# A change to a kernel

A Trainium2 kernel in Tile for eight cores. Each change is traced through the code before it is run; then its result is given, and at the end why.

## The inputs

From the reference program:

~~~python
kernel_name = 'mk_decoder_postln_d1_seqx_r8_f606eb'
~~~

The reference program's inputs, by name, type and shape, before any split over the cores:

~~~text
x: bfloat16 [1, 1024, 128]
ctx_1024: bfloat16 [1, 6404, 128]
L0_attn_qkv_w: bfloat16 [128, 384]
L0_attn_qkv_b: bfloat16 [384]
L0_attn_proj_w: bfloat16 [128, 128]
L0_attn_proj_b: bfloat16 [128]
L0_ffn_gate_w: bfloat16 [8, 128]
L0_ffn_w13_weight: bfloat16 [8, 512, 128]
L0_ffn_w2_weight: bfloat16 [8, 128, 256]
~~~

## The kernel

This version passes the check below.

~~~python
from contextlib import ExitStack
import concourse.bass as bass
from concourse import mybir
from concourse.masks import make_identity
F32 = mybir.dt.float32
F32R = mybir.dt.float32r
F16 = mybir.dt.float16
BF16 = mybir.dt.bfloat16
AF = mybir.ActivationFunctionType
ALU = mybir.AluOpType
AX = mybir.AxisListType
ET = mybir.EngineType
PSUM = bass.MemoryType.PSUM
N = 1024
F = 6404
FM = 6400
NCH = 51
E = 8
SCALE = 8.0 ** -0.5
BETA = 0.89
def input_shard_spec():
    return {}
def kernel(tc, ins, outs):
    nc = tc.nc
    x, ctx = ins["x"], ins["ctx_1024"]
    out = outs[0]
    with (
        tc.tile_pool(name="const", bufs=1) as cp,
        tc.tile_pool(name="work", bufs=1) as wp,
        tc.tile_pool(name="pp", bufs=3) as pp,
        tc.tile_pool(name="gp", bufs=5) as gp,
        tc.tile_pool(name="po", bufs=2, space=PSUM) as po,
        tc.tile_pool(name="pm", bufs=2, space=PSUM) as pm,
        tc.manual_schedule(engines={ET.PE, ET.Activation, ET.DVE, ET.Pool}),
        ExitStack() as es,
    ):
        ps_cm = tc.tile_pool(name="ps", bufs=2, space=PSUM)
        ps = ps_cm.__enter__()
        def mtile(shape, dt=F32, name="m"):
            return pm.tile(shape, dt, name=name, tag="m")
        pid = nc.vector.partition_id()
        xT = cp.tile([128, 1, N], BF16, name="xT")
        nc.sync.dma_start_transpose(out=xT[:], in_=x[0])
        wqkv = cp.tile([128, 384], BF16, name="wqkv")
        nc.scalar.dma_start(out=wqkv[:], in_=ins["L0_attn_qkv_w"][:, :])
        bq = cp.tile([1, 384], BF16, name="bq")
        nc.scalar.dma_start(out=bq[:], in_=ins["L0_attn_qkv_b"][:].unsqueeze(0))
        wpj = cp.tile([128, 128], BF16, name="wpj")
        bp = cp.tile([1, 128], BF16, name="bp")
        bvc = cp.tile([128, 1], BF16, name="bvc")
        gw = cp.tile([128, 8], BF16, name="gw")
        ctxT = cp.tile([128, 1, NCH * 128], BF16, name="ctxT")
        ctxb = cp.tile([128, NCH, 128], BF16, name="ctxb")
        w13T = cp.tile([128, 1, E * 512], BF16, name="w13T")
        w2T = cp.tile([128, 2, E * 128], BF16, name="w2T")
        nc.sync.dma_start_transpose(out=ctxT[:, :, 0:FM], in_=ctx[0, 0:FM])
        nc.sync.dma_start(out=wpj[:], in_=ins["L0_attn_proj_w"][:, :])
        nc.sync.dma_start(out=bp[:], in_=ins["L0_attn_proj_b"][:].unsqueeze(0))
        nc.sync.dma_start(out=bvc[:], in_=ins["L0_attn_qkv_b"][256:384].unsqueeze(1))
        for k in range(5):
            nc.sync.dma_start(
                out=ctxb[:, 10 * k:10 * k + 10, :],
                in_=ctx[0, 1280 * k:1280 * (k + 1)].rearrange("(c p) h -> p c h", p=128),
            )
        idf = cp.tile([128, 128], F32, name="idf")
        make_identity(nc, idf[:])
        tiny = cp.tile([1, 2], F32, name="tiny")
        nc.vector.memset(tiny[:], 0.0)
        warm = cp.tile([128, 256], BF16, name="warm")
        nc.vector.memset(warm[:], 0.0)
        v3 = wp.tile([128, 8, 16, 32], BF16, name="v3")
        nc.gpsimd.memset(v3[:, :, :, 16:32], 1.0)
        nc.scalar.activation(tiny[:, 0:1], tiny[:, 1:2], AF.Exp)
        wt = ps.tile([128, 2, 512], F32, name="wt", tag="s")
        for k in range(13):
            nc.tensor.matmul(wt[:, 0, 0:256], lhsT=warm[:, 0:128], rhs=warm[:, 0:256], start=True, stop=True)
        dirs = cp.tile([128, 2, 8], F32, name="dirs")
        dtmp = [dirs[:, 0], cp.tile([128, 8], F32, name="dt0")[:], cp.tile([128, 8], F32, name="dt1")[:], dirs[:, 1]]
        nc.vector.tensor_reduce(out=dirs[:, 0], in_=idf[:].rearrange("p (g d) -> p d g", d=8), axis=AX.X, op=ALU.add)
        g16 = cp.tile([128, 16], F32, name="g16")
        nc.vector.tensor_reduce(out=g16[:], in_=idf[:].rearrange("p (g d) -> p g d", d=8), axis=AX.X, op=ALU.add)
        for b in range(3):
            a = dtmp[b].rearrange("p (x s y) -> p x s y", s=2, y=1 << b)
            r = dtmp[b + 1].rearrange("p (x s y) -> p x s y", s=2, y=1 << b)
            nc.gpsimd.tensor_add(r[:, :, 0], a[:, :, 0], a[:, :, 1])
            nc.gpsimd.tensor_sub(r[:, :, 1], a[:, :, 0], a[:, :, 1])
        nc.gpsimd.tensor_scalar(dirs[:, 1], dirs[:, 1], 8.0 ** -0.5, None, ALU.mult)
        hb = cp.tile([128, 2, 4, 16], F32, name="hb")
        g4 = g16[:].rearrange("p (t l i) -> p t l i", t=2, l=2)
        dflat = dirs[:].rearrange("p s m -> p (s m)")
        for t in range(2):
            nc.gpsimd.tensor_mul(hb[:, t], dflat.unsqueeze(1).to_broadcast([128, 4, 16]),
                                 g4[:, t, 0, :].unsqueeze(2).to_broadcast([128, 4, 16]))
        lmk = cp.tile([128, 1], F32, name="lmk")
        nc.vector.tensor_reduce(out=lmk[:], in_=g4[:, :, 1, :], axis=AX.XY, op=ALU.add)
        m4 = cp.tile([128, 4], F32, name="m4")
        nc.vector.tensor_reduce(out=m4[:], in_=g4.rearrange("p t l i -> p i t l"), axis=AX.XY, op=ALU.add)
        nml = cp.tile([128, 1], F32, name="nml")
        nc.vector.tensor_scalar_mul(nml[:], lmk[:], -1.0)
        m0 = cp.tile([128, 1], F32, name="m0")
        nc.vector.tensor_scalar(m0[:], lmk[:], -1.0, 1.0, ALU.mult, ALU.add)
        g8 = cp.tile([128, 8], F32, name="g8")
        nc.vector.tensor_reduce(out=g8[:], in_=idf[:].rearrange("p (g m) -> p g m", m=16), axis=AX.X, op=ALU.add)
        bc = cp.tile([128, 2, 2, 4, 8], BF16, name="bc")
        nc.vector.memset(bc[:], 0.0)
        nc.vector.tensor_scalar_mul(bc[:, :, 1, :, 0], g8[:].rearrange("p (t i) -> p t i", t=2), -BETA / 128.0)
        m4f = cp.tile([128, 4, 128], BF16, name="m4f")
        nc.vector.tensor_copy(m4f[:], m4[:].unsqueeze(2).to_broadcast([128, 4, 128]))
        ones = cp.tile([1, 128], BF16, name="ones")
        nc.vector.memset(ones[:], 1.0)
        wq0 = cp.tile([128, 4, 2, 32], BF16, name="wq0")
        nc.vector.memset(wq0[:, :, 1, :], 0.0)
        bq0 = cp.tile([1, 4, 2, 32], BF16, name="bq0")
        nc.vector.memset(bq0[:], 0.0)
        ni0 = cp.tile([128, 128], BF16, name="ni0")
        nc.vector.tensor_scalar(ni0[:], idf[:], m0[:], -1.0, ALU.mult, ALU.mult)
        wk2 = cp.tile([128, 4, 2, 32], BF16, name="wk2")
        wq2 = cp.tile([128, 4, 2, 32], BF16, name="wq2")
        bq2 = cp.tile([1, 4, 2, 32], BF16, name="bq2")
        wq_v = wqkv[:, 0:128].rearrange("p (a c) -> p a c", a=4)
        wk_v = wqkv[:, 128:256].rearrange("p (a c) -> p a c", a=4)
        bq_v = bq[:, 0:128].rearrange("p (a c) -> p a c", a=4)
        for l in range(2):
            nc.vector.tensor_copy(wk2[:, :, l, :], wk_v)
            nc.vector.tensor_copy(wq2[:, :, l, :], wq_v)
            nc.scalar.copy(bq2[:, :, l, :], bq_v)
        nc.scalar.copy(bq0[:, :, 0, :], bq_v)
        def fl(t):
            return t[:].rearrange("p (u t) l c -> p u (t l c)", u=2)
        wk2f, wq2f, wq0f, bq2f, bq0f = fl(wk2), fl(wq2), fl(wq0), fl(bq2), fl(bq0)
        xo = cp.tile([128, 128], BF16, name="xo")
        nc.vector.tensor_copy(xo[:], xT[:, 0, :].rearrange("p (t r) -> p t r", r=8)[:, :, bass.ds(pid, 1)].rearrange("p t r -> p (t r)"))
        nc.vector.tensor_copy(wq0[:, :, 0, :], wq_v)
        onef = cp.tile([128, 128], F32, name="onef")
        mhalf = cp.tile([128, 1], F32, name="mhalf")
        idb = cp.tile([128, 128], BF16, name="idb")
        def late_constants():
            nc.gpsimd.memset(ctxb[:, 50, :], 0.0)
            nc.gpsimd.memset(ctxT[:, 0, FM:], 0.0)
            nc.gpsimd.memset(mhalf[:], -0.5)
            nc.gpsimd.memset(onef[:], 1.0)
            nc.gpsimd.tensor_copy(idb[:], idf[:])
            nc.sync.dma_start(out=ctxb[0:4, 50, :], in_=ctx[0, FM:F])
            with nc.allow_non_contiguous_dma(reason="four columns"):
                nc.sync.dma_start(out=ctxT[:, 0, FM:F], in_=ctx[0, FM:F].rearrange("a b -> b a"))
                nc.sync.dma_start(out=gw[:], in_=ins["L0_ffn_gate_w"][:, :].rearrange("e h -> h e"))
            nc.sync.dma_start_transpose(out=w13T[:], in_=ins["L0_ffn_w13_weight"].rearrange("e i h -> (e i) h"))
            nc.sync.dma_start_transpose(out=w2T[:], in_=ins["L0_ffn_w2_weight"].rearrange("e h i -> (e h) i"))
        kk = wp.tile([128, 2, N], BF16, name="kk")
        kk2 = wp.tile([128, 2, N], BF16, name="kk2")
        qq1 = wp.tile([128, 2, 4, 128], BF16, name="qq1")
        qq2 = wp.tile([128, 2, 4, 128], BF16, name="qq2")
        qh = [wp.tile([128, 128], BF16, name=f"qh{u}") for u in range(2)]
        aq = [wp.tile([128, 128], BF16, name=f"aq{u}") for u in range(2)]
        qz = [wp.tile([128, 128], BF16, name=f"qz{u}") for u in range(2)]
        wc = [wp.tile([128, 128], BF16, name=f"wc{u}") for u in range(2)]
        ma = [wp.tile([128, 1], F32, name=f"ma{u}") for u in range(2)]
        bcf = bc[:].rearrange("p t l i d -> p (t l i d)")
        hbf = hb[:].rearrange("p t i m -> p (t i m)")
        def kproj_mm(u, lo, hi):
            kp = mtile([128, hi - lo], name="kp")
            nc.tensor.matmul(kp[:], lhsT=wk2f[:, u, :], rhs=xT[:, 0, lo:hi], start=True, stop=True)
            return kp
        def khigh(kp, n, eng):
            kh = pp.tile([128, 512], BF16, name="kh")
            if eng is nc.scalar:
                nc.scalar.copy(kh[:, 0:n], kp[:])
            else:
                nc.vector.tensor_copy(kh[:, 0:n], kp[:])
            return kh
        def ksplit(u, lo, hi, kp, kh):
            n = hi - lo
            nc.vector.scalar_tensor_tensor(
                out=kk[:, u, lo:hi], in0=kh[:, 0:n], scalar=nml[:], in1=kp[:], op0=ALU.mult, op1=ALU.add)
            nc.gpsimd.tensor_scalar(kk2[:, u, lo:hi], kh[:, 0:n], m0[:], lmk[:], ALU.mult, ALU.add)
        def kproj(u, lo, hi):
            kp = kproj_mm(u, lo, hi)
            ksplit(u, lo, hi, kp, khigh(kp, hi - lo, nc.vector))
        def kscale(u, kp):
            nc.vector.tensor_reduce(out=ma[u][:], in_=kp[:], axis=AX.X, op=ALU.add, apply_absolute_value=True)
            nc.vector.tensor_scalar(wc[u][:], hbf, ma[u][:], None, ALU.mult)
        def vproj(b):
            vp = mtile([128, 4, 128], name="vp")
            for k in range(4):
                c = 4 * b + k
                nc.tensor.matmul(vp[:, k, :], lhsT=xT[:, 0, 128 * c:128 * (c + 1)], rhs=wqkv[:, 256:384], start=True, stop=True)
            vv = vp[:].rearrange("p c (h d) -> p c h d", d=8)
            sl = slice(4 * b, 4 * b + 4)
            nc.vector.tensor_copy(v3[:, sl, :, 0:8], vv)
            nc.vector.tensor_sub(v3[:, sl, :, 8:16], vv, v3[:, sl, :, 0:8])
        def qproj(u, pool):
            pq = pool.tile([128, 128], F32, name="pq", tag="o" if pool is po else "m")
            nc.tensor.matmul(pq[:], lhsT=wq2f[:, u, :], rhs=xo[:], start=True, stop=False)
            nc.tensor.matmul(pq[:], lhsT=bq2f[:, u, :], rhs=ones[:], start=False, stop=True)
            return pq
        def qsize(u, pool):
            hq = pool.tile([128, 128], F32, name="hq", tag="o" if pool is po else "m")
            nc.tensor.matmul(hq[:], lhsT=wc[u][:], rhs=qh[u][:], start=True, stop=True)
            nc.scalar.activation(aq[u][:], hq[:], AF.Abs)
        def zmat(u, pool):
            z = pool.tile([128, 128], F32, name="z", tag="o" if pool is po else "m")
            nc.tensor.matmul(z[:], lhsT=wq0f[:, u, :], rhs=xo[:], start=True, stop=False)
            nc.tensor.matmul(z[:], lhsT=bq0f[:, u, :], rhs=ones[:], start=False, stop=False)
            nc.tensor.matmul(z[:], lhsT=ni0[:], rhs=qh[u][:], start=False, stop=False)
            nc.tensor.matmul(z[:], lhsT=bcf, rhs=aq[u][:], start=False, stop=True)
            return z
        def expand(dst, src, u):
            nc.vector.tensor_mul(dst[:, u], src[u][:].unsqueeze(1).to_broadcast([128, 4, 128]), m4f[:])
        def S_half(s, u, c, w):
            a, b = ((kk, qq1), (kk2, qq2))[w]
            for t in range(2):
                nc.tensor.matmul(
                    s[:, t, :], lhsT=a[64 * t:64 * t + 64, u, 128 * c:128 * c + 128],
                    rhs=b[64 * t:64 * t + 64, u].rearrange("p i q -> p (i q)"),
                    start=(w == 0), stop=(w == 1))
        def S(u, c):
            s = ps.tile([128, 2, 512], F32, name="s", tag="s")
            S_half(s, u, c, 0)
            S_half(s, u, c, 1)
            return s
        def EXP(s):
            p = pp.tile([128, 2, 512], F16, name="p")
            nc.scalar.activation(p[:], s[:], AF.Exp, scale=SCALE)
            return p
        ops = [None, None]
        def PV(u, c, p):
            if c == 0:
                ops[u] = po.tile([128, 2, 128], F32, name="op", tag="o")
            for t in range(2):
                for i in range(4):
                    nc.tensor.matmul(
                        ops[u][32 * i:32 * i + 32, t, :], lhsT=v3[:, c, 8 * u + 4 * t + i, :],
                        rhs=p[:, t, 128 * i:128 * i + 128],
                        start=(c == 0 and t == 0), stop=(c == 7 and t == 1), skip_group_check=True)
        o = wp.tile([128, 128], F32, name="o")
        def epilogue(u):
            raw = [pp.tile([128, 128], F32, name=f"raw{t}") for t in range(2)]
            tp = mtile([128, 8, 32], name="tp")
            for t in range(2):
                nc.vector.tensor_copy(raw[t][:], ops[u][:, t])
                nc.tensor.transpose(tp[:, 4 * t:4 * t + 4, :], raw[t][:], idf[:])
            if u == 1:
                warm_up(2)
            rd = wp.tile([128, 8], F32, name=f"rd{u}")
            nc.vector.reciprocal(rd[:], tp[:, :, 16])
            t1 = pp.tile([128, 8, 8], F32, name="t1")
            nc.vector.tensor_reduce(out=t1[:], in_=tp[:, :, 0:16].rearrange("p h (s d) -> p h d s", s=2), axis=AX.X, op=ALU.add)
            nc.vector.tensor_mul(o[:, 64 * u:64 * u + 64].rearrange("p (h d) -> p h d", d=8), t1[:],
                                 rd[:].unsqueeze(2).to_broadcast([128, 8, 8]))
        spool = [ps, 1024]
        def warm_up(n):
            wt = spool[0].tile([128, spool[1]], F32, name="wt", tag="s")
            for k in range(n):
                nc.tensor.matmul(wt[:, 0:256], lhsT=warm[:, 0:128], rhs=warm[:, 0:256], start=True, stop=True)
        kp0 = kproj_mm(0, 0, 128)
        pq0 = qproj(0, po)
        kscale(0, kp0)
        kh0 = khigh(kp0, 128, nc.scalar)
        nc.scalar.copy(qh[0][:], pq0[:])
        ksplit(0, 0, 128, kp0, kh0)
        late_constants()
        qsize(0, pm)
        z0 = zmat(0, po)
        expand(qq1, qh, 0)
        nc.scalar.copy(qz[0][:], z0[:])
        kp0 = kproj_mm(0, 128, 512)
        kh0 = khigh(kp0, 384, nc.scalar)
        s_of, p_of = {}, {}
        s_of[0] = ps.tile([128, 2, 512], F32, name="s", tag="s")
        S_half(s_of[0], 0, 0, 0)
        expand(qq2, qz, 0)
        S_half(s_of[0], 0, 0, 1)
        ksplit(0, 128, 512, kp0, kh0)
        vproj(0)
        s_of[1] = S(0, 1)
        def q1():
            pq1 = qproj(1, pm)
            nc.scalar.copy(qh[1][:], pq1[:])
        def k1a():
            kp = kproj_mm(1, 0, 128)
            kh = khigh(kp, 128, nc.vector)
            kscale(1, kp)
            ksplit(1, 0, 128, kp, kh)
        def k1b():
            qsize(1, pm)
        def k1c():
            z1 = zmat(1, pm)
            nc.vector.tensor_copy(qz[1][:], z1[:])
        cs = wp.tile([128, 8], F32, name="cs")
        cjk = wp.tile([128, 1408], BF16, name="cjk")
        def cmax(k):
            nc.vector.tensor_reduce(out=cs[:, k:k + 1], in_=ctxb[:, 10 * k:10 * k + 10, :].rearrange("p c h -> p (c h)"),
                                    axis=AX.X, op=ALU.max, apply_absolute_value=True)
        def csquare():
            nc.scalar.activation(cjk[:], ctxb[:, 40:NCH, :].rearrange("p c h -> p (c h)"), AF.Square, accum_out=cs[:, 4:5])
        def cbound():
            c4 = wp.tile([128, 4], F32, name="c4")
            nc.vector.tensor_mul(c4[:], cs[:, 0:4], cs[:, 0:4])
            nc.vector.tensor_reduce(out=cs[:, 5:6], in_=c4[:], axis=AX.X, op=ALU.max)
            nc.vector.scalar_tensor_tensor(out=cs[:, 6:7], in0=cs[:, 5:6], scalar=128.0, in1=cs[:, 4:5], op0=ALU.mult, op1=ALU.add)
        units = [(u, c) for u in range(2) for c in range(8)]
        side = {
            0: lambda: kproj(0, 512, 1024),
            1: lambda: q1(),
            2: lambda: vproj(1),
            3: lambda: k1a(),
            4: lambda: (k1b(), expand(qq1, qh, 1)),
            5: lambda: (k1c(), kproj(1, 128, 512)),
            6: lambda: (expand(qq2, qz, 1), kproj(1, 512, 1024)),
            8: lambda: cmax(0),
            9: lambda: epilogue(0),
            10: lambda: cmax(1),
            11: lambda: cmax(2),
            12: lambda: cmax(3),
        }
        for n in range(16):
            p_of[n] = EXP(s_of[n])
            if n + 1 >= 2 and n + 1 < 16:
                s_of[n + 1] = S(*units[n + 1])
            if n >= 1:
                PV(*units[n - 1], p_of[n - 1])
            if n in side:
                side[n]()
        bvb = wp.tile([128, 128], BF16, name="bvb")
        nc.gpsimd.tensor_copy(bvb[:], bvc[:].to_broadcast([128, 128]))
        gwf = wp.tile([128, 8], F32, name="gwf")
        nc.gpsimd.tensor_copy(gwf[:], gw[:])
        PV(*units[15], p_of[15])
        csquare()
        warm_up(2)
        epilogue(1)
        y = po.tile([128, 128], F32, name="y", tag="o")
        nc.tensor.matmul(y[:], lhsT=xo[:], rhs=idb[:], start=True, stop=False)
        nc.tensor.matmul(y[:], lhsT=bvb[:], rhs=wpj[:], start=False, stop=False)
        nc.tensor.matmul(y[:], lhsT=ones[:], rhs=bp[:], start=False, stop=False)
        warm_up(3)
        nc.scalar.activation(tiny[:, 0:1], tiny[:, 1:2], AF.Gelu_apprx_tanh)
        oT = mtile([128, 128], name="oT")
        nc.tensor.transpose(oT[:], o[:], idf[:])
        warm_up(3)
        oh = wp.tile([128, 128], BF16, name="oh")
        ol = wp.tile([128, 128], BF16, name="ol")
        cbound()
        nc.scalar.copy(oh[:], oT[:])
        nc.vector.tensor_sub(ol[:], oT[:], oh[:])
        nc.tensor.matmul(y[:], lhsT=oh[:], rhs=wpj[:], start=False, stop=False)
        nc.tensor.matmul(y[:], lhsT=ol[:], rhs=wpj[:], start=False, stop=True)
        ca = mtile([128, 1], name="ca")
        nc.tensor.matmul(ca[:], lhsT=onef[:], rhs=cs[:, 6:7], start=True, stop=True)
        warm_up(11)
        ps_cm.__exit__(None, None, None)
        px = es.enter_context(tc.tile_pool(name="px", bufs=4, space=PSUM))
        spool[:] = [px, 512]
        def layernorm(src, dst, between=None):
            st = pp.tile([128, 6], F32, name="st")
            nc.vector.bn_stats(st[:], src)
            mv = pp.tile([128, 2], F32, name="mv")
            nc.vector.bn_aggr(mv[:], st[:])
            ve = pp.tile([128, 1], F32, name="ve")
            nc.vector.tensor_scalar_add(ve[:], mv[:, 1:2], 1e-5)
            rs = pp.tile([128, 1], F32, name="rs")
            nc.gpsimd.tensor_tensor(rs[:], ve[:], mhalf[:], ALU.pow)
            xc = pp.tile([128, 128], F32, name="xc")
            nc.vector.tensor_scalar_sub(xc[:], src, mv[:, 0:1])
            if between is not None:
                between()
            nc.vector.tensor_scalar_mul(dst, xc[:], rs[:])
        al = wp.tile([128, 1], F32, name="al")
        ia = wp.tile([128, 1], F32, name="ia")
        def hscale():
            ci = wp.tile([128, 1], F32, name="ci")
            nc.vector.tensor_scalar_max(ci[:], ca[:], 1e-30)
            nc.vector.reciprocal(ci[:], ci[:])
            nc.vector.tensor_scalar(al[:], ci[:], 450.0, 1.0, ALU.mult, ALU.min)
            nc.vector.reciprocal(ia[:], al[:])
        x1 = wp.tile([128, 128], F32, name="x1")
        layernorm(y[:], x1[:])
        x1T = mtile([128, 128], name="x1T")
        nc.tensor.transpose(x1T[:], x1[:], idf[:])
        xh = wp.tile([128, 128], BF16, name="xh")
        xl = wp.tile([128, 128], BF16, name="xl")
        warm_up(2)
        nc.scalar.copy(xh[:], x1T[:])
        nc.vector.tensor_sub(xl[:], x1T[:], xh[:])
        hscale()
        acc = po.tile([128, 128], F32, name="acc", tag="o")
        nu = (NCH + 3) // 4
        def S2(k):
            n = min(4, NCH - 4 * k)
            s = px.tile([128, 4, 128], F32, name="s2", tag="s")
            order = ([(w, j) for w in range(2) for j in range(n)] if k == 0
                     else [(w, j) for j in range(n) for w in range(2)])
            for w, j in order:
                c = 4 * k + j
                nc.tensor.matmul(s[:, j, :], lhsT=ctxT[:, 0, 128 * c:128 * c + 128], rhs=(xh, xl)[w][:],
                                 start=(w == 0 and (j == 0 or k > 0)), stop=(w == 1), skip_group_check=(k == 0))
            return s
        def GH(k, s):
            n = min(4, NCH - 4 * k)
            g = gp.tile([128, 4, 128], F32, name="g")
            nc.scalar.activation(g[:, 0:n], s[:, 0:n], AF.Gelu_apprx_tanh)
            h = gp.tile([128, 4, 128], F16, name="h")
            nc.vector.scalar_tensor_tensor(out=h[:, 0:n], in0=s[:, 0:n], scalar=al[:], in1=g[:, 0:n],
                                           op0=ALU.mult, op1=ALU.mult)
            return h
        def AV(k, h):
            n = min(4, NCH - 4 * k)
            for j in range(n):
                c = 4 * k + j
                nc.tensor.matmul(acc[:], lhsT=h[:, j, :], rhs=ctxb[:, c, :], start=(c == 0), stop=(c == NCH - 1))
        hk = {}
        for k in range(nu + 3):
            if k < nu:
                hk[k] = GH(k, S2(k))
            if k >= 3:
                AV(k - 3, hk[k - 3])
        nc.scalar.activation(tiny[:, 0:1], tiny[:, 1:2], AF.Silu)
        y2 = wp.tile([128, 128], F32, name="y2")
        warm_up(14)
        nc.vector.scalar_tensor_tensor(out=y2[:], in0=acc[:], scalar=ia[:], in1=x1[:], op0=ALU.mult, op1=ALU.add)
        x2 = wp.tile([128, 128], F32, name="x2")
        layernorm(y2[:], x2[:])
        ev = wp.tile([128, 8, 128], BF16, name="ev")
        with tc.collective(replica_groups=[list(range(8))], shared_outs=[ev[:]], sems=1) as cc:
            (recv,) = cc.sems
            x2T = mtile([128, 128], name="x2T")
            nc.tensor.transpose(x2T[:], x2[:], idf[:])
            warm_up(2)
            x2b = wp.tile([128, 128], BF16, name="x2b")
            x2f = wp.tile([128, 128], F32, name="x2f")
            nc.scalar.copy(x2b[:], x2T[:])
            nc.vector.tensor_copy(x2f[:], x2T[:])
            gus, sis, acs, oes, tes = {}, {}, {}, {}, {}
            def GU(e):
                gus[e] = px.tile([128, 4, 128], F32, name="gu", tag="s")
                for j in range(4):
                    col = e * 512 + 128 * j
                    nc.tensor.matmul(gus[e][:, j, :], lhsT=w13T[:, 0, col:col + 128], rhs=x2b[:], start=True, stop=True)
            def SILU(e):
                sis[e] = gp.tile([128, 2, 128], F32, name="si")
                nc.scalar.activation(sis[e][:], gus[e][:, 0:2, :], AF.Silu)
            def MUL(e):
                acs[e] = gp.tile([128, 2, 128], BF16, name="ac")
                nc.vector.tensor_mul(acs[e][:], gus[e][:, 2:4, :], sis[e][:])
            def OE(e):
                if e % 2 == 0:
                    oe = po.tile([128, 2, 128], F32, name="oe", tag="o")
                    oes[e], oes[e + 1] = oe[:, 0], oe[:, 1]
                for j in range(2):
                    nc.tensor.matmul(oes[e], lhsT=acs[e][:, j, :], rhs=w2T[:, j, 128 * e:128 * e + 128],
                                     start=(j == 0), stop=(j == 1))
            def SCL(e):
                tes[e] = gp.tile([128, 128], BF16, name="te")
                nc.scalar.activation(tes[e][:], oes[e], AF.Copy, scale=cw[:, e:e + 1])
            def SUM(e):
                nc.tensor.matmul(ym[:], lhsT=idb[:], rhs=tes[e][:], start=(e == 0), stop=(e == 5))
            GU(0)
            lg = mtile([128, 8], name="lg")
            nc.tensor.matmul(lg[:], lhsT=x2f[:], rhs=gwf[:], start=True, stop=True)
            GU(1)
            GU(2)
            GU(3)
            ym = mtile([128, 128], name="ym")
            for e in range(4):
                SILU(e)
            lg3 = lg[:].rearrange("p (g e) -> p g e", e=2)
            lp = wp.tile([128, 4, 2], F32, name="lp")
            nc.vector.tensor_copy(lp[:], lg3)
            gm8 = wp.tile([128, 4, 2], F32, name="gm8")
            nc.vector.tensor_max(gm8[:], lp[:, :, 0:1].to_broadcast([128, 4, 2]), lp[:, :, 1:2].to_broadcast([128, 4, 2]))
            gt = wp.tile([128, 8], F32, name="gt")
            nc.vector.max(gt[:], gm8[:].rearrange("p g e -> p (g e)"))
            mk = wp.tile([128, 8], F32, name="mk")
            nc.vector.tensor_scalar(mk[:], gm8[:].rearrange("p g e -> p (g e)"), gt[:, 2:3], -1e30, ALU.is_lt, ALU.mult)
            lm = wp.tile([128, 8], F32, name="lm")
            nc.vector.tensor_add(lm[:], lp[:].rearrange("p g e -> p (g e)"), mk[:])
            MUL(0)
            t8 = wp.tile([128, 8], F32, name="t8")
            nc.vector.max(t8[:], lm[:])
            MUL(1)
            df = wp.tile([128, 1], F32, name="df")
            nc.vector.tensor_sub(df[:], t8[:, 0:1], t8[:, 1:2])
            th = wp.tile([128, 1], F32, name="th")
            nc.scalar.activation(th[:], df[:], AF.Tanh, scale=0.5)
            MUL(2)
            c2 = wp.tile([128, 8], F32, name="c2")
            nc.vector.tensor_scalar(c2[:], lm[:], t8[:, 1:2], None, ALU.is_ge)
            MUL(3)
            w2s = wp.tile([128, 1], F32, name="w2s")
            nc.vector.tensor_scalar(w2s[:], th[:], -0.5, 0.5, ALU.mult, ALU.add)
            c1 = wp.tile([128, 8], F32, name="c1")
            nc.vector.tensor_scalar(c1[:], lm[:], t8[:, 0:1], th[:], ALU.is_ge, ALU.mult)
            cw = wp.tile([128, 8], F32, name="cw")
            nc.vector.scalar_tensor_tensor(out=cw[:], in0=c2[:], scalar=w2s[:], in1=c1[:], op0=ALU.mult, op1=ALU.add)
            for e in range(4):
                GU(e + 4)
                OE(e)
                SILU(e + 4)
                MUL(e + 4)
            for e in range(4):
                SCL(e)
            SUM(0)
            SUM(1)
            OE(4)
            OE(5)
            SUM(2)
            SUM(3)
            OE(6)
            OE(7)
            for e in range(4, 6):
                SCL(e)
                SUM(e)
            ya = wp.tile([128, 128], F32, name="ya")
            nc.vector.tensor_add(ya[:], ym[:], x2[:])
            yb = wp.tile([128, 128], F32, name="yb")
            nc.vector.scalar_tensor_tensor(out=yb[:], in0=oes[6], scalar=cw[:, 6:7], in1=ya[:], op0=ALU.mult, op1=ALU.add)
            y3 = wp.tile([128, 128], F32, name="y3")
            nc.vector.scalar_tensor_tensor(out=y3[:], in0=oes[7], scalar=cw[:, 7:8], in1=yb[:], op0=ALU.mult, op1=ALU.add)
            x3 = wp.tile([128, 128], BF16, name="x3")
            layernorm(y3[:], x3[:])
            cc.remote_dma_broadcast_einops(ev[:], x3[:], remote_sem=recv, repeat="R p f -> S p R f")
            cc.wait_inc(recv, 16, acquire=[ev[:]])
        nc.sync.dma_start(out=out[0].rearrange("(p r) f -> p r f", r=8), in_=ev[:])
~~~

## The check

Each version is built for the chip and then run in the instruction-level simulator with its race detector on. The run must end, and the outputs must be finite and agree with the reference within bounds. A version can fail by a data race, a semaphore race, a deadlock, NaN or inf, wrong values, a read of memory that it has not written, or a refusal by the build. The simulator fills memory that was never written with NaN and refuses most reads of bytes that still belong to an earlier tile. Tile gives a tile its slot at its first write; tiles of one tag take their slots in the order in which the code first writes them, while other ready work may be reordered; a deadlock over slots is found when the kernel is built. The race detector takes semaphore waits and drains, with what follows from them, as order. Queue order serves between TensorE's matmuls and transposes, except in the row-tile case below; on another engine it does not order a compute instruction's write after an earlier compute instruction's read, whatever the distance. It also counts as data races, when nothing orders them, two engines on one PSUM bank and 32-partition quadrant, reads included; two matmuls from different row tiles of one tiling mode into one bank and quadrant; and two Pool instructions in which different Q7 cores both read or both write the same 16 partitions, the cores being counted from each operand's start partition. A wait on an engine's compute instruction covers its earlier compute instructions. Most reads of SBUF or PSUM bytes last written under another tensor's name are refused, padding included.

## Change 1, to the kernel above

~~~diff
--- before.py
+++ after.py
@@ -18,6 +18,8 @@
 E = 8
 SCALE = 8.0 ** -0.5
 BETA = 0.89
+DEN_LO = 1e3
+DEN_HI = 1e8
 def input_shard_spec():
     return {}
 def kernel(tc, ins, outs):
@@ -233,6 +235,7 @@
                         rhs=p[:, t, 128 * i:128 * i + 128],
                         start=(c == 0 and t == 0), stop=(c == 7 and t == 1), skip_group_check=True)
         o = wp.tile([128, 128], F32, name="o")
+        safe = wp.tile([128, 16], F32, name="safe")
         def epilogue(u):
             raw = [pp.tile([128, 128], F32, name=f"raw{t}") for t in range(2)]
             tp = mtile([128, 8, 32], name="tp")
@@ -243,10 +246,15 @@
                 warm_up(2)
             rd = wp.tile([128, 8], F32, name=f"rd{u}")
             nc.vector.reciprocal(rd[:], tp[:, :, 16])
+            dn = wp.tile([128, 8], F32, name=f"dn{u}")
+            nc.vector.tensor_copy(dn[:], tp[:, :, 16])
             t1 = pp.tile([128, 8, 8], F32, name="t1")
             nc.vector.tensor_reduce(out=t1[:], in_=tp[:, :, 0:16].rearrange("p h (s d) -> p h d s", s=2), axis=AX.X, op=ALU.add)
             nc.vector.tensor_mul(o[:, 64 * u:64 * u + 64].rearrange("p (h d) -> p h d", d=8), t1[:],
                                  rd[:].unsqueeze(2).to_broadcast([128, 8, 8]))
+            dc = wp.tile([128, 8], F32, name=f"dc{u}")
+            nc.vector.tensor_scalar(dc[:], dn[:], DEN_LO, DEN_HI, ALU.max, ALU.min)
+            nc.vector.tensor_tensor(safe[:, 8 * u:8 * u + 8], dc[:], dn[:], ALU.is_equal)
         spool = [ps, 1024]
         def warm_up(n):
             wt = spool[0].tile([128, spool[1]], F32, name="wt", tag="s")
@@ -347,6 +355,8 @@
         nc.tensor.matmul(y[:], lhsT=ol[:], rhs=wpj[:], start=False, stop=True)
         ca = mtile([128, 1], name="ca")
         nc.tensor.matmul(ca[:], lhsT=onef[:], rhs=cs[:, 6:7], start=True, stop=True)
+        nsafe = mtile([1, 16], name="nsafe")
+        nc.tensor.matmul(nsafe[:], lhsT=onef[:, 0:1], rhs=safe[:], start=True, stop=True)
         warm_up(11)
         ps_cm.__exit__(None, None, None)
         px = es.enter_context(tc.tile_pool(name="px", bufs=4, space=PSUM))
@@ -361,9 +371,9 @@
             rs = pp.tile([128, 1], F32, name="rs")
             nc.gpsimd.tensor_tensor(rs[:], ve[:], mhalf[:], ALU.pow)
             xc = pp.tile([128, 128], F32, name="xc")
-            nc.vector.tensor_scalar_sub(xc[:], src, mv[:, 0:1])
             if between is not None:
                 between()
+            nc.vector.tensor_scalar_sub(xc[:], src, mv[:, 0:1])
             nc.vector.tensor_scalar_mul(dst, xc[:], rs[:])
         al = wp.tile([128, 1], F32, name="al")
         ia = wp.tile([128, 1], F32, name="ia")
@@ -374,7 +384,54 @@
             nc.vector.tensor_scalar(al[:], ci[:], 450.0, 1.0, ALU.mult, ALU.min)
             nc.vector.reciprocal(ia[:], al[:])
         x1 = wp.tile([128, 128], F32, name="x1")
-        layernorm(y[:], x1[:])
+        nsum = wp.tile([1, 1], F32, name="nsum")
+        unsafe = wp.tile([1, 1], mybir.dt.int32, name="unsafe")
+        def count():
+            nc.vector.tensor_reduce(out=nsum[:], in_=nsafe[:], axis=AX.X, op=ALU.add)
+            nc.vector.tensor_scalar(unsafe[:], nsum[:], -1.0, 2048.0, ALU.mult, ALU.add)
+        layernorm(y[:], x1[:], count)
+        flag = nc.values_load(unsafe[0:1, 0:1], engines=(ET.PE, ET.Activation, ET.DVE, ET.Pool), min_val=0, max_val=2048,
+                              skip_runtime_bounds_check_because="2048 minus a count of at most 2048 ones")
+        with tc.If(flag != 0, preferred_fallthrough_block=False):
+            for h in range(16):
+                u, t, i = h // 8, h // 4 % 2, h % 4
+                rows = slice(64 * t, 64 * t + 64)
+                sx = [px.tile([128, 512], F32, name="sx", tag="s") for _ in range(2)]
+                for b in range(2):
+                    for w, (ka, qa) in enumerate(((kk, qq1), (kk2, qq2))):
+                        nc.tensor.matmul(sx[b][:], lhsT=qa[rows, u, i, :], rhs=ka[rows, u, 512 * b:512 * b + 512],
+                                         start=(w == 0), stop=(w == 1))
+                mx = pp.tile([128, 4], F32, name="mx")
+                for b in range(2):
+                    nc.vector.tensor_reduce(out=mx[:, b:b + 1], in_=sx[b][:], axis=AX.X, op=ALU.max)
+                nc.vector.tensor_max(mx[:, 2:3], mx[:, 0:1], mx[:, 1:2])
+                nc.vector.tensor_scalar_mul(mx[:, 3:4], mx[:, 2:3], -SCALE)
+                pr = gp.tile([128, 2, 512], F32, name="pr")
+                pt = gp.tile([128, 2, 512], F16, name="pt")
+                for b in range(2):
+                    nc.scalar.activation(pr[:, b, :], sx[b][:], AF.Exp, bias=mx[:, 3:4], scale=SCALE)
+                for b in range(2):
+                    tx = px.tile([128, 512], F32, name="tx", tag="s")
+                    for k in range(4):
+                        nc.tensor.transpose(tx[:, 128 * k:128 * k + 128], pr[:, b, 128 * k:128 * k + 128], idf[:])
+                    nc.vector.tensor_copy(pt[:, b, :], tx[:])
+                ox = px.tile([128, 32], F32, name="ox", tag="s")
+                for c in range(8):
+                    nc.tensor.matmul(ox[:], lhsT=pt[:, c // 4, 128 * (c % 4):128 * (c % 4) + 128], rhs=v3[:, c, h, :],
+                                     start=(c == 0), stop=(c == 7))
+                rx = pp.tile([128, 1], F32, name="rx")
+                nc.vector.reciprocal(rx[:], ox[:, 16:17])
+                os = pp.tile([128, 8], F32, name="os")
+                nc.vector.tensor_reduce(out=os[:], in_=ox[:, 0:16].rearrange("p (s d) -> p d s", s=2), axis=AX.X, op=ALU.add)
+                nc.vector.tensor_scalar_mul(o[:, 8 * h:8 * h + 8], os[:], rx[:])
+            yx = px.tile([128, 128], F32, name="yx", tag="s")
+            oTx = px.tile([128, 128], F32, name="oTx", tag="s")
+            nc.tensor.transpose(oTx[:], o[:], idf[:])
+            nc.scalar.copy(oh[:], oTx[:])
+            nc.vector.tensor_sub(ol[:], oTx[:], oh[:])
+            for k, (a, b) in enumerate(((xo, idb), (bvb, wpj), (ones, bp), (oh, wpj), (ol, wpj))):
+                nc.tensor.matmul(yx[:], lhsT=a[:], rhs=b[:], start=(k == 0), stop=(k == 4))
+            layernorm(yx[:], x1[:])
         x1T = mtile([128, 128], name="x1T")
         nc.tensor.transpose(x1T[:], x1[:], idf[:])
         xh = wp.tile([128, 128], BF16, name="xh")
~~~

### Trace

1. Hunks in order.
   - Two constants, DEN_LO and DEN_HI.
   - A `safe` tile, [128,16] F32, in wp.
   - In `epilogue`: `dn` and `dc` tiles, a copy from `tp`, a clamp and an `is_equal` into `safe`.
   - A PSUM tile of tag "m", `nsafe` [1,16], with one matmul after `ca`.
   - In `layernorm`, the `xc` subtraction moves below `between()`.
   - New `nsum`, `unsafe` (int32) and `count`; a `values_load` on PE, Activation, DVE and Pool; and a `tc.If` block.
   - That block recomputes attention with px tag "s", new pp tags (mx, rx, os) and new gp tags (pr, pt). It rewrites `o`, `oh`, `ol` and `x1`.

2. Are the bytes of `safe` written before the matmul reads them? `epilogue(0)` writes columns 0:8 and `epilogue(1)` writes 8:16, through `safe[:, 8 * u:8 * u + 8]`. Both are issued before `nsafe`. `dn` copies `tp[:, :, 16]`, which the transposes fill; the ones in `v3[:, :, :, 16:32]` make that column the denominator. `dc` is written whole before `is_equal`. Every byte has its writer.

3. Is the count legal and exact? `lhsT=onef[:, 0:1]` and `rhs=safe[:]` are F32 with K=128, giving [1,16] in one bank. Sixteen sums of at most 128 ones are exact, and their total is at most 2048. `tensor_reduce` has one PSUM input and an F32 output. `tensor_scalar` then forms 2048 minus the sum into int32 in SBUF, an exact integer in the range the load declares. `onef` is set in `late_constants`.

4. Does `nsafe` upset the "m" slots (two)? The tail sequence was tp, oT, ca, x1T; it is now tp, oT, ca, nsafe, x1T. With oT in slot A, ca takes B. `nsafe` needs A back: the readers of oT are `nc.scalar.copy(oh[:], oT[:])` and the `ol` subtraction, both issued earlier and waiting on nothing later. So `nsafe` takes A.

5. Next is x1T. `ca` is read only in `hscale()`, issued on DVE after `xl`, and `xl` reads x1T. If x1T had to take B, PE would wait on DVE's `hscale` while DVE sat at `xl` waiting on PE: a cycle, with DVE under `manual_schedule`. Is B forced? `nsafe` has one reader, the reduce in `count`, which runs inside `layernorm(y[:], x1[:], count)` before the transpose into x1T. So A is free again when x1T is first written. A slot given at first write from whatever is free is A, and B stays with `ca` until `hscale`. A strict rotation would give B and the cycle. Slot assignment at first write points to the free slot, but no printed line shows the allocator's choice, so a small doubt stays.

6. Later "m" tiles: x2T, lg and ym follow x1T. `ca` is released at `hscale` and x1T at `xl`, both before x2T. Three tiles over two slots with x2T read first is unchanged.

7. The moved subtraction: `xc` reads `src` and `mv`, both still live. `y` is in po and its slot is wanted only by later tiles. For the other layernorm calls `between` is None, so their order is unchanged. DVE runs `count` while Pool computes the pow, and `count` needs only the `nsafe` matmul, issued on PE before `warm_up(11)`. No circular wait appears.

8. The load and the branch: the four engines read `unsafe` after DVE writes it. That is an ordinary tracked dependency. All engine work inside the block is on PE, Activation and DVE, with Pool for the pow in `layernorm`, so the engine list covers it; no DMA is issued there. How the If treats manual scheduling is not printed.

9. Is the branch correct if taken? A denominator outside 1e3 to 1e8 is possible, since the exponent carries a shift from `bc`. Head h=0: u=0, t=0, i=0, rows 0:64. h=6: u=0, t=1, i=2, rows 64:128. h=15: u=1, t=1, i=3. PV uses `8 * u + 4 * t + i`, which equals h, and `o` takes columns 8h, matching `64 * u` plus 8 per head. `expand` masks by i, so `qa[rows, u, i, :]` keeps both l halves. The two matmul passes match `S_half` with the operands swapped, giving [128 q, 512 keys].

10. The softmax there: the max over both halves is multiplied by -SCALE and used as bias, so every exponent is at most about 0. `pr` is F32 and is transposed into F32 `tx`, then copied to F16 `pt`. Chunk c reads `pt[:, c // 4, 128 * (c % 4):...]`, which is keys 128c, against `v3[:, c, h, :]`. Column 16 is the denominator, at least about 1. Results are finite and closer to exact softmax than the shifted path. The final five matmuls repeat those of `y`.

11. Row tiles and banks: `sx` matmuls have K=64 at row 0 or 64. Each `sx[b]` bank sees only one row tile for a given h. Its next user gets the slot only after the Activation reads. The two `sx` tiles and `tx` take distinct px slots, so distinct banks. The Trainium skill's PSUM page warns that different row tiles may not access one bank at the same time; here a slot release lies between.

12. px slots (four): sx0, sx1, tx0, tx1, then ox. ox needs sx0, whose readers (DVE max, Activation exp) are issued before it. For h=1, sx needs sx1 and tx0, read before. `yx` and `oTx` coexist and use two slots. After the block, `warm_up` and S2 ask for slots already read. No cycle forms.

13. Rewrites in the block: `o` after its earlier transpose, `oh` and `ol` after the earlier `y` matmuls, `x1` after the first layernorm. These are WAR and WAW pairs on named tiles, which get tracked semaphores. `xo`, `bvb`, `bp`, `idb`, `ones`, `kk`, `kk2`, `qq1` and `qq2` are not overwritten earlier.

14. Space: `pr` adds 5 × 4096 bytes and `pt` 5 × 2048, about 30 KiB. const is near 50 KiB, work near 32, pp near 16 and gp near 24, so the total is about 152 KiB, far below 208. PSUM stays at 2 + 2 + 4 banks.

15. Weighing: the only place with a path to failure is x1T's slot, with deadlock as the outcome if slots rotate. A lesser one is a refusal by the builder of the If under manual scheduling. The riskiest new access is `nsafe` in oT's slot, closed by `nc.vector.tensor_reduce(out=nsum[:], in_=nsafe[:], axis=AX.X, op=ALU.add)` ahead of x1T. The forecast is a pass, with deadlock as the runner-up.

Verdict before the run: it passes the check (chance of passing: 72 in 100).

### Result

The version passed the check.

## Why change 1 passed

A near version deadlocked:

~~~text
concourse.bass_interp.DeadlockException: Deadlock detected!
Tile ox_723 (needed by I-695, BassTileConditionalBlock from kernel.py::395) is waiting for a slot of tag 'm' of pool 'pm' (bufs=2); only 1 of that tag's slots is held (by ca_651), but this control-flow block can't start until as many are free as its body uses.
If the tiles on a line above must be live at the same time, raise bufs= for their tag or give some of them another tag.
Core 0, ins I-1374, InstMatmult from kernel.py::436 deadlocked waiting for instruction I-1372, InstTensorScalarPtr from kernel.py::377 to complete in instruction I-1374
[cut]
~~~

From that version to this one:

~~~diff
--- before.py
+++ after.py
@@ -416,5 +416,5 @@
                         nc.tensor.transpose(tx[:, 128 * k:128 * k + 128], pr[:, b, 128 * k:128 * k + 128], idf[:])
                     nc.vector.tensor_copy(pt[:, b, :], tx[:])
-                ox = mtile([128, 32], name="ox")
+                ox = px.tile([128, 32], F32, name="ox", tag="s")
                 for c in range(8):
                     nc.tensor.matmul(ox[:], lhsT=pt[:, c // 4, 128 * (c % 4):128 * (c % 4) + 128], rhs=v3[:, c, h, :],
@@ -425,6 +425,6 @@
                 nc.vector.tensor_reduce(out=os[:], in_=ox[:, 0:16].rearrange("p (s d) -> p d s", s=2), axis=AX.X, op=ALU.add)
                 nc.vector.tensor_scalar_mul(o[:, 8 * h:8 * h + 8], os[:], rx[:])
-            yx = mtile([128, 128], name="yx")
-            oTx = mtile([128, 128], name="oTx")
+            yx = px.tile([128, 128], F32, name="yx", tag="s")
+            oTx = px.tile([128, 128], F32, name="oTx", tag="s")
             nc.tensor.transpose(oTx[:], o[:], idf[:])
             nc.scalar.copy(oh[:], oTx[:])
~~~

The riskiest place is which PSUM pool serves the tiles inside the new `tc.If` block. When the block starts, `ca` still holds one of the two slots of tag "m", because its reader `nc.vector.tensor_scalar_max(ci[:], ca[:], 1e-30)` sits in `hscale()`, called after the block. The message states the rule that decides: a control-flow block cannot start until as many slots of a tag are free as its body uses.

In the near version `ox`, `yx` and `oTx` came from `mtile`. The body then wanted both "m" slots while `ca` held one and could be released only after the block, so the build found the deadlock over `ox_723`, naming `ca_651`.

Here the three lines read `px.tile(..., tag="s")`. The body takes nothing from tag "m". Pool px has four slots of "s", and it is opened by `px = es.enter_context(...)` just before. In the printed lines no "s" tile of px is written before the block: `warm_up(11)` still used `ps`, and the `layernorm` before the block calls none. So four slots are free at entry, and `ca` may stay where it is.

`nsafe` takes the "m" slot that `ca` does not hold, and its only reader, in `count`, comes before the block; `x1T` follows in that slot.

On a chip. No chip run of this version is shown, and a pass in the simulator leaves that open.

The trace in hindsight. The forecast was right, but the deciding risk was never asked: step 12 recycles px slots one tile at a time, "`ox` needs sx0", and never counts what the block needs free at entry, nor `ca` held across it. Step 5 comes nearest, finding that `ca` lives until `hscale`; its doubt about strict rotation, a guess, is settled by the pass.

Step 14 holds where it says "const is near 50 KiB". The tiles `ctxT` and `ctxb` are 51·128·2 = 13,056 bytes each, `w13T` 8,192, `w2T` 4,096 and `xT` 2,048: 40,448 bytes; the smaller tiles add about 9 KiB, so near 48.5 KiB. The doubt about the If under manual scheduling is settled for the build by the pass. Whether the arm was taken in the run is not shown, so steps 9 and 10 are not run.

To carry over. When a conditional block is added to a Tile kernel, count per tag the slots its body takes for tiles first written in it and check that so many are free at entry, given every tile written before the block whose last use comes inside or after it.
